# A change to a kernel

A Trainium2 kernel in Tile. Each change is traced through the code before it is run; then its result is given, and at the end why.

## The kernel

This version passes the check below. Parts that the changes do not touch are left out, as marked.

~~~python
from contextlib import ExitStack
import concourse.bass as bass
import concourse.tile as tile
from concourse import mybir
from concourse._compat import with_exitstack
F32 = mybir.dt.float32
BF16 = mybir.dt.bfloat16
I32 = mybir.dt.int32
U32 = mybir.dt.uint32
AF = mybir.ActivationFunctionType
ALU = mybir.AluOpType
AX = mybir.AxisListType
B, T, D, H, HD, LAT = 16, 128, 256, 16, 16, 32
P = 128
NS = 6
W3 = 3 * 4
VW = HD + 1
FF = 704
NFC = 6
HID = 1024
EPS = 1e-5
COLS = [
# ... lines 23 to 25 left out
ROWS = [
# ... lines 27 to 29 left out
NADD = 3 * 512 + 2 * H * VW + D
BIASES = [
# ... lines 32 to 36 left out
NB = 896 + H * VW + D
def _places(parts):
    at, out = 0, {}
    for name, n in parts:
        out[name] = slice(at, at + n)
        at += n
    return out, at
COL, NCOL = _places(COLS)
ROW, NROW = _places(ROWS)
ARRAYS = [
# ... lines 47 to 58 left out
class Clock:
    def __init__(self):
        self.free = dict(PE=0.0, V=0.0, S=0.0, GP=0.0, Q=1.0)
        self.wrote, self.read = {}, {}
        self.mode = self.table = None
        self.last = 0.0
        self.kept = set()
        self.fresh = {}
    def wait(self, out, ins):
        begin = max(self.free["PE"], self.read.get(self.key(out), ("", 0.0))[1] + 0.06)
        return max((self.wrote.get(self.key(i), ("", 0.0))[1] + 0.06 for i in ins), default=0.0) - begin
    @staticmethod
    def key(ap):
        t = getattr(ap, "tensor", None)
        return getattr(t, "name", None) if t is not None else getattr(ap, "name", None)
    def run(self, eng, out, ins, cost, after=0.0):
        at = self.free[eng]
        k = self.key(out)
        for by, when in (self.wrote.get(k, (eng, 0.0)), self.read.get(k, (eng, 0.0))):
# ... lines 78 to 86 left out
        self.last = max(self.last, end + after)
    def load(self, out, size, small=False):
        self.free["Q"] += size * P / (0.28e6 if not small else 0.1e6)
        self.wrote[self.key(out)] = ("Q", self.free["Q"] + 2.0)
    def ends(self, ap):
        return float("inf") if self.key(ap) in self.kept else self.done(ap)
    def done(self, ap):
        return max(t.get(self.key(ap), ("", 0.0))[1] for t in (self.wrote, self.read))
def _cols(ap):
    n = 1
    for s in ap.shape[1:]:
        n *= s
    return n
class Timed:
    def __init__(self, clock, name, engine):
        self._c, self._n, self._e = clock, name, engine
        self.engine = engine.engine
        self.filler = None
    def fill(self, out, ins):
        bank = self._c.fresh.pop(Clock.key(out), None)
        if bank is None or self.filler is None:
            return
        lhsT, rhs = self.filler
        cost = 512 / 2400.0 * 1.04
        for _ in range(int(0.7 * self._c.wait(out, ins) / cost)):
            self._c.run("PE", bank, (), cost, 0.17)
            self._e.matmul(bank, lhsT=lhsT, rhs=rhs, start=True, stop=True)
    def _cost(self, op, out, ins, silu=False):
        n = max([_cols(out)] + [_cols(i) for i in ins])
        if self._n == "PE":
# ... lines 117 to 129 left out
        if self._n == "S":
            cost = 0.175 + n * 0.00081 + 0.09 * columns
            if op == "activation":
                table = "silu" if silu else "exp"
                if table != self._c.table:
                    cost += 1.28
                    self._c.table = table
            return cost, 0.0
        if self._n == "V":
            if op == "reciprocal":
                return 0.16 + n * 0.0062, 0.0
            if any("ps" in str(Clock.key(i)) for i in ins) or op in ("tensor_reduce", "bn_stats"):
                return 0.15 + n / 960.0, 0.0
            if op in ("tensor_scalar", "tensor_copy") and not columns:
# ... lines 144 to 150 left out
    def __getattr__(self, op):
        f = getattr(self._e, op)
        def call(*args, **kw):
            aps = [v for v in list(args) + list(kw.values()) if hasattr(v, "dtype") and hasattr(v, "shape")]
            if self._n == "PE":
                self.fill(aps[0], aps[1:])
            cost, after = self._cost(op, aps[0], aps[1:], AF.Silu in args)
            self._c.run(self._n, aps[0], aps[1:], cost, after)
            return f(*args, **kw)
        return call
@with_exitstack
def decoder_kernel(ctx: ExitStack, tc: tile.TileContext, a: dict, out: bass.AP):
    nc = tc.nc
    clock = Clock()
    V, S, PE, GP = (
        Timed(clock, n, e) for n, e in (("V", nc.vector), ("S", nc.scalar), ("PE", nc.tensor), ("GP", nc.gpsimd))
    )
    const = ctx.enter_context(tc.tile_pool(name="const", bufs=1))
    own = ctx.enter_context(tc.tile_pool(name="own", bufs=1))
    wk = ctx.enter_context(tc.tile_pool(name="wk", bufs=2))
    sm = ctx.enter_context(tc.tile_pool(name="sm", bufs=4))
    ps_s = ctx.enter_context(tc.tile_pool(name="ps_s", bufs=1, space=bass.MemoryType.PSUM))
    ps_p = ctx.enter_context(tc.tile_pool(name="ps_p", bufs=4, space=bass.MemoryType.PSUM))
    turns = {}
    def turn(name, n):
        turns[name] = turns.get(name, -1) + 1
        return turns[name] % n
    rings = {}
    size = {}
    opened = []
    def ring(pool, tag, bufs, shape, dtype, name):
        t = pool.tile(shape, dtype, tag=tag, name=name, bufs=bufs)
        held = rings.setdefault(tag, [])
        size[tag] = bufs
        opened.append(t)
        clock.kept.add(clock.key(t))
        if len(held) >= bufs:
            old = min(held, key=clock.ends)
            held.remove(old)
            clock.read[Clock.key(t)] = ("", clock.done(old))
        held.append(t)
        return t
    def mine(s, tag, shape, name, dtype=F32):
        return ring(own, f"{tag}{s}", 1, shape, dtype, name)
    w = {}
    def load(name, queue, shape=None, src=None):
        w[name] = const.tile(list(shape or a[name].shape), F32, tag=name, name=name)
        queue.dma_start(out=w[name], in_=a[name] if src is None else src)
        clock.load(w[name], 4 * _cols(w[name]))
    def load_heads(name, at=0, n=H, queue=nc.sync):
        if name not in w:
            w[name] = const.tile([P, 2, a[name].shape[2] // 2], F32, tag=name, name=name)
        src = a[name][:, :, 32 * at : 32 * (at + n)].rearrange("p k (h d) -> p k h d", d=32)
        for kc in range(2):
            queue.dma_start(
                out=w[name][:, kc, HD * at : HD * (at + n)].rearrange("p (h d) -> p h d", d=HD),
                in_=src[:, kc, :, :HD],
            )
            clock.load(w[name], 4 * HD * n, True)
    incoming = {}
    def load_input(b):
        s = b % NS
        t = mine(s, f"x{turn(f'x{s}', 2)}_", [P, 2, P], f"xT_in_{b}")
        nc.sync.dma_start(out=t, in_=a["xT"][:, :, b * T : (b + 1) * T])
        if b < 3:
            clock.load(t, 8 * P)
        else:
            arrives(t)
        incoming[b] = t
    def arrives(t):
        clock.wrote[clock.key(t)] = ("Q", max(clock.free["PE"], clock.free["Q"]) + 2.5)
    def raw(pool, tag, shape, src, queue, **kw):
        t = pool.tile(list(shape), F32, tag=tag, name=f"raw_{tag}", **kw)
        queue.dma_start(out=t, in_=src)
        clock.load(t, 4 * _cols(t))
        return t
    ctx.enter_context(tc.manual_schedule(engines={PE.engine, V.engine, S.engine, GP.engine, nc.sync.engine}))
    load("cols", nc.scalar)
    load("w_qkv", nc.sync, (P, 2, 2 * D), a["w_qkv"][:, :, : 2 * D])
    for name in ("w_q2l", "w_q2l_p"):
        load(name, nc.scalar)
    load_input(0)
    for name in ("cosT", "sinT", "w_kv2l", "w_kv2l_p", "w_wqk"):
        load(name, nc.sync)
    raw_v = raw(wk, "e", (P, 2, D), a["w_qkv"][:, :, 2 * D :], nc.scalar, bufs=4)
    brow = own.tile([P, NB - 896], F32, tag="A3", name="brow")
    GP.memset(brow, 0.0)
    for g in range(4):
        n = 512 if g < 3 else NB - 896
        nc.scalar.dma_start(
            out=brow[32 * g : 32 * g + 3, :n], in_=a["rows"][:, 512 * g : 512 * g + n].partition_broadcast(3)
        )
    clock.load(brow, 4 * 512 * 12 // P, True)
    raw_l2o = raw(own, "C3", (P, 4 * VW), a["w_l2o"], nc.sync)
    load_input(1)
    raws = {"w_gate": [], "w_up": []}
    for name, at, tag, n in (
        ("w_gate", 0, "e", 2), ("w_gate", 2, "A", 2), ("w_gate", 4, "B", 2),
        ("w_up", 0, "C", 2), ("w_up", 2, "D", 2), ("w_up", 4, "t2", 2),
    ):
        src = a[name][:, at : at + n, :]
        if tag in ("e", "t2"):
            t = raw(wk, tag, (P, n, D), src, nc.sync, bufs=4 if tag == "e" else 3)
        else:
            t = raw(own, f"{tag}{NS - 1}", (P, n, D), src, nc.sync)
        raws[name] += [(t, i, at + i) for i in range(0, n, 2)]
        if at == 0 and name == "w_gate":
            load_input(2)
    load("w_cproj", nc.sync)
    for name in ("w_x0kv", "w_x0q", "blk"):
        load(name, nc.sync)
    cols = w["cols"]
    def col(name, i=0):
        s = COL[name].start + i
        return cols[:, s : s + 1]
    def row(name):
        at = ROW[name]
        return rows[:, at.start - NADD : at.stop - NADD]
    ident = const.tile([P, P], F32, tag="ident", name="ident")
    GP.memset(ident, 0.0)
    GP.affine_select(
        out=ident, in_=ident, compare_op=ALU.not_equal, fill=1.0, base=0, pattern=[[-1, P]], channel_multiplier=1
    )
    unit = const.tile([P, 32], F32, tag="unit", name="unit")
    V.tensor_reduce(unit, ident.rearrange("p (r i) -> p i r", i=32), AX.X, ALU.add)
    later = const.tile([P, 2], F32, tag="later", name="later")
    V.tensor_scalar(later[:, 0:1], unit[:, 0:1], 1.0, None, ALU.subtract)
    V.tensor_tensor(later[:, 1:2], later[:, 0:1], unit[:, 1:2], ALU.add)
    group = const.tile([P, 4], F32, tag="group", name="group")
    V.tensor_reduce(group, ident.rearrange("p (g i) -> p g i", i=32)[:, :, :3], AX.X, ALU.add)
    sel = const.tile([P, 4, P], BF16, tag="sel", name="sel")
    V.tensor_copy(sel, group.unsqueeze(2).to_broadcast([P, 4, P]))
    b1 = COL["b1"].start
    starts = {"qkv": 0, "x0q": COL["x0q"].start, "b1": b1, "b1b": b1 + 4}
    starts.update({(n, o): COL[n].start + o for n in ("a1q", "a1k2", "x1k") for o in range(2)})
    wides = {}
    for i, name in enumerate(starts):
        if i % 2 == 0:
            pair = own.tile([P, 2, P], F32, tag=("v", "y", "yT", "x0_", "x1_")[i // 2] + str(NS - 1), name="wide")
        wides[name] = pair[:, i % 2, :]
    def widen(name):
        at = starts[name]
        columns = cols[:, at : at + 8 : 2] if isinstance(name, tuple) else cols[:, at : at + 4]
        GP.tensor_copy(
            wides[name].rearrange("p (g i) -> p g i", i=32), columns.unsqueeze(2).to_broadcast([P, 4, 32])
        )
    widen("qkv")
    ones3 = const.tile([P, P], BF16, tag="ones3", name="ones3")
    GP.memset(ones3, 1.0)
    ident_b = const.tile([P, P], BF16, tag="ident_b", name="ident_b")
    GP.tensor_copy(ident_b, ident)
    wqk_b = const.tile([P, 1], F32, tag="wqk_b", name="wqk_b")
    GP.tensor_scalar(wqk_b, col("wqk"), LAT**-0.5, None, ALU.mult)
    causal = const.tile([P, 5, 64], BF16, tag="causal", name="causal")
    for i in range(0, 5, 2):
        n = min(2, 5 - i)
        cm = wk.tile([P, 2, 64], F32, tag="bd", name="cm", bufs=1)
# ... lines 308 to 314 left out
    maxima = [const.tile([P, 4, 32], BF16, tag=f"maxima{i}", name=f"maxima{i}") for i in range(2)]
# ... lines 316 to 318 left out
    half = const.tile([P, 1], F32, tag="half", name="half")
    GP.memset(half, -0.5)
    pick = const.tile([P, 4], BF16, tag="pick", name="pick")
    pick_f = const.tile([P, 4], F32, tag="pick_f", name="pick_f")
    V.tensor_reduce(pick_f, unit[:, :W3].rearrange("p (i c) -> p c i", c=4), AX.X, ALU.add)
    V.tensor_copy(pick, pick_f)
    terms = const.tile([P, 1], F32, tag="terms", name="terms")
    V.tensor_scalar(terms, unit[:, 0:1], -998244352.0, None, ALU.mult)
    for i, term in ((1, -1753088.0), (2, -2560.0)):
        V.scalar_tensor_tensor(terms, unit[:, i : i + 1], term, terms, ALU.mult, ALU.add)
    parity, parity_half = (const.tile([P, 2], F32, tag=n, name=n) for n in ("parity", "parity_half"))
    for o in range(2):
        V.tensor_reduce(
            parity[:, o : o + 1], ident.rearrange("p (g o d) -> p o g d", o=2, d=HD)[:, o], AX.XY, ALU.add
        )
    dense = [const.tile([P, P], F32, tag=f"dense{o}", name=f"dense{o}") for o in range(2)]
# ... lines 335 to 342 left out
    strict = const.tile([P, P], F32, tag="strict", name="strict")
# ... lines 344 to 348 left out
    rows = const.tile([P, NROW - NADD], F32, tag="rows", name="rows")
    nc.gpsimd.dma_start(out=rows, in_=a["rows"][:, NADD:].partition_broadcast(P))
    clock.load(rows, 4 * (NROW - NADD))
    l2o = own.tile([P, H * VW], F32, tag="B3", name="l2o")
    nc.gpsimd.dma_start(out=l2o, in_=a["rows"][:, ROW["l2o"]].partition_broadcast(P))
    clock.load(l2o, 4 * H * VW)
    def psum(pool, tag, shape, name, dtype=F32):
        t = ring(pool, tag, 4, [P, 512], F32, "ps_" + name)
        clock.fresh[Clock.key(t)] = t[:, :]
        if dtype != F32:
            t = t.bitcast(dtype)
        n = 1
        for s in shape:
            n *= s
        v = t[:, :n]
        if len(shape) == 2:
            v = v.rearrange("p (a b) -> p a b", b=shape[1])
        elif len(shape) == 3:
            v = v.rearrange("p (a b c) -> p a b c", b=shape[1], c=shape[2])
        return v
    def bank(shape, name, dtype=F32):
        return psum(ps_p, "p", shape, name, dtype)
    def work(tag, bufs, shape, name, dtype=F32):
        return ring(wk, tag, bufs, shape, dtype, name)
    now = []
    def small(n, tag, name):
        return ring(sm, f"{tag}{now[-1].s}", 1, [P, n], F32, name)
    def three_terms(dst, src, n):
        left = src
        for i in range(2):
            t = work("silu", 1, [P, n], "term", BF16)
            S.copy(t, left)
            to = dst if i == 1 else work("fC", 1, [P, n], "left")
            V.scalar_tensor_tensor(to, t, later[:, i : i + 1], left, ALU.mult, ALU.add)
            left = to
    bts = [
        (at, const.tile([P, n], BF16, tag=f"bt{at}", name=f"bt{at}"))
        for at, n in ((0, P), (P, 3 * P), (4 * P, 3 * P), (7 * P, NB - 7 * P))
    ]
    def bt(at, n):
        first, t = [i for i in bts if i[0] <= at][-1]
        return t[:, at - first : at - first + n]
    def bias_block(p, name, spread):
        if spread:
            for o in range(2):
                PE.matmul(p, lhsT=wides[name, o], rhs=dense[o], start=(o == 0), stop=(o == 1))
        else:
            PE.matmul(p, lhsT=wides[name], rhs=ident, start=True, stop=True)
    def bias_blocks(*blocks):
        at, n = blocks[0][0], len(blocks)
        p = bank((n, P), f"bias_{at}")
        for i, (_, name, spread) in enumerate(blocks):
            bias_block(p[:, i, :], name, spread)
        t = work("t2", 3, [P, n * P], f"bias_{at}")
        S.copy(t, p)
        three_terms(bt(at, n * P), t, n * P)
    bias_blocks((0, "qkv", False))
    PE.filler = (ident_b, ones3.unsqueeze(1).to_broadcast([P, 4, P]))
    place = {name: (g, c, n) for name, g, c, n in BIASES}
    three_terms(bt(896, NB - 896), brow, NB - 896)
    g, c, n = place["a1p"]
    twice = bt(c, n)[32 * g : 32 * g + 32, :]
    GP.tensor_scalar(twice, twice, 2.0, None, ALU.mult)
    bl = const.tile([P, H * VW], BF16, tag="bl", name="bl")
    def bias_row(p, name, waits=()):
        PE.fill(p, waits)
        if name == "l2o":
            g, src = 0, bl
        else:
            g, c, n = place[name]
            src = bt(c, n)
        PE.matmul(p, lhsT=sel[:, g, :], rhs=src, start=True, stop=False)
    def moments(h, name):
        yield "V", h
        st = small(6, "bnst", f"st_{name}")
        V.bn_stats(st, h)
        mv = small(2, "bnmv", f"mv_{name}")
        V.bn_aggr(mv, st)
        yield "GP", mv
        t = small(3, "rstd", f"rstd_{name}")
        GP.tensor_scalar(t[:, 0:1], mv[:, 1:2], EPS, None, ALU.add)
        r = t[:, 1:2]
        GP.tensor_tensor(r, t[:, 0:1], half, ALU.pow)
        return mv[:, 0:1], r, t[:, 2:3]
    def layernorm(dst, h, name):
        m, r, mr = yield from moments(h, name)
        GP.tensor_scalar(mr, m, r, -1.0, ALU.mult, ALU.mult)
        yield "S", mr, h
        S.activation(dst, h, AF.Identity, bias=mr, scale=r)
    def layernorm_affine(dst, h, g, shift, name):
        m, r, _ = yield from moments(h, name)
        yield "V", m
        V.scalar_tensor_tensor(h, h, m, row(g), ALU.subtract, ALU.mult)
        yield "V", r, shift, h
        V.scalar_tensor_tensor(dst, h, r, shift, ALU.mult, ALU.add)
    xs = {}
    def new_x(b, s, name):
        k = turn(f"x{s}", 2)
        return mine(s, f"x{k}_", [P, D], f"x_{name}_{b}")
    def transposed(src, n_chunks, dst, name):
        yield "PE", "p", src
        t = bank((n_chunks, P), f"tr_{name}")
        for i in range(n_chunks):
            PE.transpose(t[:, i, :], src[:, i * P : (i + 1) * P], ident)
        yield "S", t
        S.copy(dst, t)
    def project(p, weight, rhs, bias):
        PE.fill(p, [rhs])
        g, c, n = place[bias]
        PE.matmul(p, lhsT=bt(c, P), rhs=sel[:, g : g + n // P, :], start=True, stop=False)
        for c in range(p.shape[1]):
            for kc in range(2):
                PE.matmul(
                    p[:, c, :], lhsT=weight[:, kc, c * P : (c + 1) * P], rhs=rhs[:, kc, :], start=False,
                    stop=(kc == 1 and c == p.shape[1] - 1),
                )
    def product(p, lhsT, weight, name):
        bias_row(p, name, [lhsT])
        n = lhsT.shape[1]
        for c in range(n):
            PE.matmul(p, lhsT=lhsT[:, c, :], rhs=weight[:, c, :], start=False, stop=(c == n - 1))
    def by_groups(ss, lhsT, rhs, start, stop):
        for c in range(4):
            for r in range(4):
                PE.matmul(ss[:, r, c, :], lhsT=lhsT(r, c), rhs=rhs(r, c), start=start, stop=stop and c == 3)
    def quad(name):
        t = ring(ps_s, "s", 1, [P, 4, 512], F32, "ps_" + name)
        clock.fresh[Clock.key(t)] = t[:, 0, :]
        return t.rearrange("p r (c n) -> p r c n", n=P)
    def by_parity(dst, p):
        for o in range(2):
            S.activation(dst[:, 2 * o : 2 * o + 2, :], p, AF.Identity, scale=parity[:, o : o + 1])
    def attention(b, s, q, k, v, masked, name):
        nq = q.shape[1]
        pairs = nq == 2
        rs = [slice(32 * r, 32 * r + 32) for r in range(4)]
        def begin(ss, transposed_):
            for g in range(4 if masked is None else 0):
                for r in range(4):
                    at = 96 + 32 * (r - g)
                    PE.matmul(
                        ss[rs[g], r, :, :], lhsT=ident_b[rs[r], rs[r]],
                        rhs=causal[rs[r], at : at + P].unsqueeze(1).to_broadcast([32, 4, P]), start=True, stop=False,
                    )
            for r in range(4):
                if masked is not None:
                    m = masked[32 * r : 32 * r + 3, :]
                    o = ones3[32 * r : 32 * r + 3, :]
                    PE.matmul(
                        ss[:, r], lhsT=m if transposed_ else o,
                        rhs=(o if transposed_ else m).unsqueeze(1).to_broadcast([3, 4, P]), start=True, stop=False,
                    )
        yield "PE", "quad", "mx", q, k
        ss = quad(f"s_{name}")
        begin(ss, False)
        by_groups(ss, lambda r, c: q[rs[r], c % nq, :], lambda r, c: k[rs[r], c, :], False, True)
        yield "V", ss
        nm = small(16, "nm", f"nm_{name}")
        V.tensor_reduce(nm, ss.rearrange("p r c n -> p (r c) n"), AX.X, ALU.max, negate=True)
        nm = nm.rearrange("p (r c) -> p r c", c=4)
        mx = spare.pop(0)
        left = small(16, "left", f"left_{name}").rearrange("p (r c) -> p r c", c=4)
        V.tensor_copy(mx[:, :, 0:4], nm)
        V.tensor_tensor(left, nm, mx[:, :, 0:4], ALU.subtract)
        V.tensor_copy(mx[:, :, 4:8], left)
        V.tensor_tensor(mx[:, :, 8:12], left, mx[:, :, 4:8], ALU.subtract)
        yield "PE", "p", mx
        t = bank((P,), f"tm_{name}", BF16)
        PE.transpose(t, mx.rearrange("p r c -> p (r c)"), ident_b)
        release("mx", [mx])
        spare.append(mx)
        yield "S", "mT", t
        mT = work("mT", 2, [P, P], f"mT_{name}", BF16)
        S.copy(mT, t)
        yield "PE", "quad", "e", mT
# ... lines 524 to 528 left out
        for c in range(4):
            for r in range(4):
                PE.matmul(st[:, r, c, :], lhsT=k[rs[r], c, :], rhs=q[rs[r], c % nq, :], start=masked is None, stop=False)
            for r in range(4):
                PE.matmul(
                    st[:, r, c, :], lhsT=pick[w3[r], c : c + 1].to_broadcast([W3, P]), rhs=mT[w3[r], :],
                    start=False, stop=masked is None or c == 3,
                )
        pair = [work("e", 4, [P, 2, 4, P], f"e_{name}_{i}") for i in range(2)]
        for i in range(2):
            yield "S", st, *pair
# ... lines 540 to 556 left out
        release("e", pair)
        yield "S", "t2", yp
        ys = work("t2", 3, [P, 4, P], f"ys_{name}")
        S.copy(ys, yp)
        yield "PE", "p", ys
# ... lines 562 to 574 left out
    def with_bias(b, s, name, tag):
        t = mine(s, tag, [P, D], f"xb_{name}_{b}")
        GP.tensor_tensor(t, xs[b], row(name), ALU.add)
        return t
    def features(y, s, name):
        yT = mine(s, "yT", [P, 2, P], f"yT_{name}")
        yield from transposed(y, 2, yT, name)
        return yT
    def out_proj(yT, weight, bias, residual, s, name):
        yield "PE", "p", yT
        p = bank((D,), f"op_{name}")
        product(p, yT, weight, bias)
        yield "V", p
        h = mine(s, "yT", [P, D], f"h_{name}")
        V.tensor_tensor(h, p, residual, ALU.add)
        return h
    def to_grid(dst, src, n, size, top, least, magic, low, name):
        width = n * size
        lock = "fC" if width > D else "fc"
        yield "V", lock, src
        st = work(lock, 1, [P, width], f"fc_{name}")
        s3 = src.rearrange("p (n s) -> p n s", s=size)
        am, sc, rc = (ring(sm, k + lock, 1, [P, n], F32, f"{k}_{name}") for k in ("am", "sc", "rc"))
        V.tensor_reduce(am, s3, AX.X, ALU.max, apply_absolute_value=True)
# ... lines 599 to 602 left out
        yield "V", rc, sc, st
        xn = dst
        x3 = xn.rearrange("p (n s) -> p n s", s=size)
        V.tensor_tensor(x3, s3, rc.unsqueeze(2).to_broadcast([P, n, size]), ALU.mult)
        yield "V", xn, sc, st
        V.tensor_scalar(st.bitcast(U32), xn.bitcast(U32), 0x7F800000, None, ALU.bitwise_and)
        V.tensor_scalar(st, st, 1.0, magic, ALU.max, ALU.mult)
        if low is None:
            yield "S", "silu", xn, st, sc
            ab = work("silu", 1, [P, width], f"ft_{name}")
            S.activation(ab, xn, AF.Abs)
            yield "V", ab, st, sc
            V.scalar_tensor_tensor(xn, ab, -(2.0**-23), xn, ALU.mult, ALU.add)
        yield "V", xn, st, sc
        V.tensor_tensor(xn, xn, st, ALU.add)
        V.tensor_tensor(xn, xn, st, ALU.subtract)
        yield "V", xn, sc, st
        V.tensor_tensor(
            dst.rearrange("p (n s) -> p n s", s=size), x3, sc.unsqueeze(2).to_broadcast([P, n, size]), ALU.mult
        )
    def fp4(dst, src, width, name):
        yield from to_grid(dst, src, width // 16, 16, 6.0, 1e-12, 1.5 * 2.0**22, 1.0 - 2.0**-23, name)
    def fp6(dst, src, width, name):
        yield from to_grid(dst, src, width // 32, 32, 7.5, 1e-30, 1.5 * 2.0**20, None, name)
    wv = const.tile([P, 2, H * VW], F32, tag="wv", name="wv")
    def fold_values():
        yield "PE", "p"
        t = bank((4, P), "fold_t")
        for kc in range(2):
            for oc in range(2):
                PE.transpose(t[:, 2 * kc + oc, :], raw_v[:, kc, oc * P : (oc + 1) * P], ident)
        yield "S", t
        vT = own.tile([P, 4, P], F32, tag="B4", name="fold_vT")
        S.copy(vT, t)
        yield "PE", "p"
        t = bank((P,), "fold_k")
        PE.transpose(t, w["w_kv2l"], ident)
        kT = own.tile([P, P], F32, tag="D4", name="fold_kT")
        S.copy(kT, t)
        yield "PE", "p"
        p = bank((4 * VW,), "fold_m")
        PE.matmul(p, lhsT=kT, rhs=raw_l2o, start=True, stop=True)
        m = own.tile([P, 8 * VW], F32, tag="A4", name="fold_md")
        GP.memset(m, 0.0)
        S.copy(m[:64, : 4 * VW], p[:64, :])
        S.copy(m[64:, 4 * VW :], p[64:, :])
        yield "PE", "p2", "fC", "silu"
        for kc in range(2):
            p = bank((H * VW,), f"fold_w{kc}")
            for oc in range(2):
                PE.matmul(
                    p[:, oc * 8 * VW : (oc + 1) * 8 * VW], lhsT=vT[:, 2 * kc + oc, :], rhs=m, start=True, stop=True
                )
            S.copy(wv[:, kc, :], p)
        p = bank((H * VW,), "fold_b")
        for oc in range(2):
            PE.matmul(
                p[:, oc * 8 * VW : (oc + 1) * 8 * VW], lhsT=col("qkv", 4 + oc).to_broadcast([P, P]), rhs=m,
                start=True, stop=False,
            )
            for i in range(2):
                at = (2 * oc + i) * 4 * VW
                PE.matmul(
                    p[:, at : at + 4 * VW], lhsT=col("kv2l").to_broadcast([P, P]), rhs=raw_l2o, start=False, stop=(i == 1)
                )
        V.tensor_tensor(l2o, p, l2o, ALU.add)
        three_terms(bl, l2o, H * VW)
        release("wv", [bl, wv])
    def later_biases():
        for blocks in (
            ((128, "x0q", False), (256, "a1q", True), (384, "a1k2", True)),
            ((512, "x1k", True), (640, "b1", False), (768, "b1b", False)),
        ):
            yield "PE", "p", "t2", "fC", "silu"
            bias_blocks(*blocks)
        release("bt", [t for _, t in bts])
    def values(s, name):
        v = mine(s, "v", [P, H * VW + HD], f"v_{name}")
        GP.memset(v[:, H * VW :], 0.0)
        return v
    def l0_attn(b, s):
        if b not in incoming:
            load_input(b)
        xT = incoming[b]
        xs[b] = new_x(b, s, "in")
        nc.sync.dma_start(out=xs[b], in_=a["x"][b])
        yield "PE", "p", xT
        p = bank((4, P), f"qk_{b}")
        project(p, w["w_qkv"], xT, "qkv")
        qk = mine(s, "A", [P, 4, P], f"qk_{b}")
        yield "S", p
        S.copy(qk, p)
        cos = w["cosT"].unsqueeze(1).to_broadcast([P, 4, P])
        sin = w["sinT"].unsqueeze(1).to_broadcast([P, 4, P])
        q = mine(s, "B", [P, 4, P], f"q0_{b}")
        k = mine(s, "C", [P, 4, P], f"k0_{b}")
        rot = mine(s, "D", [P, 4, P], f"rot_{b}")
        yield "PE", "quad", qk
        ps = quad(f"lat_{b}")
        PE.fill(ps, [qk])
        parts = [(x + y, x, y, 2 * j) for j, x in enumerate(("q2l", "kv2l")) for y in ("", "_p")]
        for i, (name, _, _, at) in enumerate(parts):
            for c in range(2):
                for r in range(4):
# ... lines 707 to 710 left out
                    )
        for j, dst in ((0, rot), (2, k)):
            yield "V", "t22", ps
            ro = [work("t2", 3, [P, 4, P], f"rope{i}_{j}_{b}") for i in range(2)]
            for i, tab in enumerate((cos, sin)):
                V.scalar_tensor_tensor(ro[i], ps[:, :, j + i, :], col(parts[j + i][0]), tab, ALU.add, ALU.mult)
            yield "GP", *ro, *([ps] if j == 0 else [])
            GP.tensor_tensor(dst, ro[0], ro[1], ALU.add)
        yield "PE", "p", rot
        p = bank((4, P), f"qfk_{b}")
        PE.matmul(p, lhsT=w["w_wqk"], rhs=rot, start=True, stop=True)
        yield "S", p
        S.activation(q, p, AF.Identity, bias=wqk_b, scale=LAT**-0.5)
        yield "PE", "p", "wv", xT
        p = bank((H * VW,), f"v0_{b}")
        product(p, xT, wv, "l2o")
        yield "S", p
        v = values(s, f"a0_{b}")
        S.copy(v[:, : H * VW], p)
        y = yield from attention(b, s, q, k, v, None, f"a0_{b}")
        yield "PE", "bt", y
        yT = yield from features(y, s, f"a0_{b}")
        h = yield from out_proj(yT, w["w_cproj"], "cproj", xs[b], s, f"a0_{b}")
        xs[b] = new_x(b, s, "a0")
        yield from layernorm(xs[b], h, f"a0_{b}")
    def context(b, s, name):
        t = mine(s, "ctx", [P, 2, P], f"ctx_{name}_{b}")
        nc.sync.dma_start(out=t, in_=a["ctxT"][:, :, b * T : (b + 1) * T])
        arrives(t)
        return t
    def l0_xattn(b, s, ctx_):
# ... lines 742 to 747 left out
        xT = yield from features(xs[b], s, f"x0_{b}")
        yield "PE", "p2", kv, xT
        p2 = bank((2, P), f"x0m_{b}")
        for c in range(2):
            PE.matmul(
                p2[:, c, :], lhsT=kv[:, c * P : (c + 1) * P], rhs=kv[:, D + c * P : D + (c + 1) * P],
                start=True, stop=True,
            )
        p = bank((2, P), f"x0q_{b}")
        project(p, w["w_x0q"], xT, "x0q")
        yield "S", p, p2
        qT = mine(s, "B", [P, 2, P], f"x0q_{b}")
        S.copy(qT, p)
        yield "V", "bd", p2
        bd = work("bd", 1, [P, 2, P], f"bd_{b}")
        V.tensor_tensor(bd, p2, w["blk"].unsqueeze(1).to_broadcast([P, 2, P]), ALU.mult)
        yield "PE", "p", bd, qT
        p3 = bank((2, P), f"x0a_{b}")
        for c in range(2):
            PE.matmul(p3[:, c, :], lhsT=qT[:, c, :], rhs=bd[:, c, :], start=True, stop=True)
        yield "V", p3
        h = mine(s, "yT", [P, D], f"h_x0_{b}")
        V.tensor_tensor(h, p3.rearrange("p a b -> p (a b)"), xs[b], ALU.add)
        xb = with_bias(b, s, "x0b", "y")
        z = mine(s, "C", [P, D], f"z_x0_{b}")
        yield from layernorm_affine(z, h, "x0g", xb, f"x0i_{b}")
        xs[b] = new_x(b, s, "x0")
        yield from layernorm(xs[b], z, f"x0_{b}")
    gu = const.tile([P, 2, 2, FF], F32, tag="gu", name="gu")
    down = const.tile([P, NFC, D], F32, tag="down", name="qw_down")
    wf = const.tile([P, 2, D], F32, tag="qw_f1", name="qw_f1")
    def quantised_weights():
        yield ("V",)
        downs = []
        for which, name in enumerate(("w_gate", "w_up")):
            for t, i, j in raws[name]:
                q = t[:, i : i + 2, :].rearrange("p j d -> p (j d)")
                yield from fp4(q, q, 2 * D, f"{name}_{j}")
                yield "PE", "p"
                p = bank((4, P), f"wt_{name}_{j}")
                for jj in range(2):
                    for kc in range(2):
                        PE.transpose(p[:, 2 * kc + jj, :], q[:, jj * D + kc * P : jj * D + (kc + 1) * P], ident)
                n = min(2 * P, FF - j * P)
                yield "S", p
                for kc in range(2):
                    S.copy(
                        gu[:, which, kc, j * P : j * P + n],
                        p[:, 2 * kc : 2 * kc + 2, :].rearrange("p j n -> p (j n)")[:, :n],
                    )
            for at, n in ((0, 384), (384, 320)):
                q = mine(NS - 1, "ABCD"[len(downs)], [P, n], f"raw_down_{which}_{at}")
                nc.sync.dma_start(out=q, in_=a["w_down"][:, which, at : at + n])
                downs.append((which, at // P, n, q))
        for j, f0, n, q in downs:
            yield from fp4(q, q, n, f"down_{j}_{f0}")
            yield "PE", "p"
            t = bank((3, P), f"wt_down_{j}_{f0}")
            for f in range(3):
                m = min(P, n - f * P)
                PE.transpose(t[:m, f, :], q[:, f * P : f * P + m], ident)
            yield "S", t
            if f0 == 0:
                S.copy(down[:, 0:3, j * P : (j + 1) * P], t)
            else:
                S.copy(down[:, 3:5, j * P : (j + 1) * P], t[:, 0:2, :])
                S.copy(down[:64, 5, j * P : (j + 1) * P], t[:64, 2, :])
        release("gu", [gu, down])
        release("place", [gu])
        for j in range(2):
            yield "V", "t2"
            q = work("t2", 3, [P, D], f"raw_f1_{j}")
            nc.sync.dma_start(out=q, in_=a["w_f1"][:, j, :])
            arrives(q)
# ... lines 822 to 824 left out
    def l0_ffn(b, s):
# ... lines 826 to 831 left out
        for j in range(2):
            cs = slice(j * w2, (j + 1) * w2)
            yield "PE", "p2", qT
            pg, pu = (bank((w2,), f"{n}_{b}_{j}") for n in ("pg", "pu"))
            for which, p in enumerate((pg, pu)):
                for kc in range(2):
                    PE.matmul(p, lhsT=qT[:, kc, :], rhs=gu[:, which, kc, cs], start=(kc == 0), stop=(kc == 1))
            yield "S", "silu", pg, pu
            si = work("silu", 1, [P, w2], f"silu_{b}_{j}")
            S.activation(si, pg, AF.Silu)
            yield "V", si, pu
# ... lines 843 to 860 left out
        r = mine(s, "yT", [P, D], f"h_f0_{b}")
        V.tensor_tensor(r, p, xs[b], ALU.add)
        xs[b] = new_x(b, s, "f0")
        yield from layernorm(xs[b], r, f"f0_{b}")
    def l1_attn(b, s):
# ... lines 866 to 885 left out
        for o in range(2):
            GP.tensor_scalar(
                ka[:, 2 * o : 2 * o + 2, :], ka[:, 2:4, :], parity_half[:, o : o + 1], parity_half[:, o : o + 1],
                ALU.mult, ALU.add,
            )
        v = values(s, f"a1_{b}")
# ... lines 892 to 907 left out
        for c in range(4):
            for r in range(4):
                PE.matmul(ss[:, r, c, :], lhsT=ka[rs[r], c, :], rhs=qa[rs[r], c % 2, :], start=True, stop=True)
        pair = [work("e", 4, [P, 2, 4, P], f"maT_{b}_{i}") for i in range(2)]
        yield "V", ss, *pair
        V.tensor_tensor(
# ... lines 914 to 927 left out
        for i in range(2):
            PE.matmul(p[:, i, :], lhsT=y[:, i * P : (i + 1) * P], rhs=ident, start=(i == 0), stop=False)
        for i in range(2):
            for o in range(2):
# ... lines 932 to 944 left out
    def l1_xattn(b, s, ctx_):
        yield "V", "mi"
        mi = work("mi", 2, [P, P], f"mi_{b}", I32)
        nc.sync.dma_start(out=mi, in_=a["mask"][:, b * T : (b + 1) * T].partition_broadcast(P))
        q = mine(s, "B", [P, 2, P], f"x1q_{b}")
        k = mine(s, "C", [P, 4, P], f"x1k_{b}")
        arrives(mi)
        yield "V", "mb", mi
        mb = work("mb", 2, [P, P], f"mb_{b}")
        V.tensor_scalar(mb, mi, 0.0, None, ALU.not_equal)
        mr = mine(s, "mr", [P, P], f"mr_{b}", BF16)
# ... lines 956 to 974 left out
        S.activation(q, p, AF.Identity, scale=HD**-0.5)
# ... lines 976 to 982 left out
        for i in range(2):
# ... lines 984 to 986 left out
            yield "S", p
            ff.append(mine(s, "AD"[i], [P, 4, P], f"ff{i}_{b}"))
            S.activation(ff[i], p, AF.Relu)
        xb = with_bias(b, s, "be2", "B")
# ... lines 991 to 993 left out
        for c in range(8):
            PE.matmul(p, lhsT=ff[c // 4][:, c % 4, :], rhs=w["w_2"][:, c, :], start=False, stop=(c == 7))
        yield "V", p
        h = mine(s, "yT", [P, D], f"h_ff_{b}")
        V.tensor_tensor(h, p, t, ALU.add)
        z = mine(s, "y", [P, D], f"z_x1_{b}")
        yield from layernorm_affine(z, h, "g2", xb, f"x1j_{b}")
        xs[b] = new_x(b, s, "x1")
        yield from layernorm(xs[b], z, f"x1_{b}")
    def l1_ffn(b, s):
        yield "V", xs[b]
        if b + NS < B:
            load_input(b + NS)
        q = mine(s, "y", [P, D], f"f1q_{b}")
        yield from fp6(q, xs[b], D, f"f1_{b}")
        qT = yield from features(q, s, f"f1_{b}")
        h = yield from out_proj(qT, wf, "f1", xs[b], s, f"f1_{b}")
        y = mine(s, "y", [P, D], f"out_{b}")
        yield from layernorm(y, h, f"f1_{b}")
        nc.sync.dma_start(out=out[b], in_=y)
    def stages(b, s):
        ctx_ = context(b, s, "")
        yield from l0_attn(b, s)
        yield from l0_xattn(b, s, ctx_)
        yield from l0_ffn(b, s)
        yield from l1_attn(b, s)
        yield from l1_xattn(b, s, ctx_)
        yield from l1_ffn(b, s)
        release(f"place{s}", [xs[b]])
    places = {"quad": ("s", 1), "p": ("p", 1), "p2": ("p", 2), "t2": ("t2", 1), "t22": ("t2", 2)}
    places.update((tag, (tag, 1)) for tag in ("fc", "fC", "silu", "bd", "mT", "mi", "mb"))
    free = {"e": [0.0, 0.0], "mx": [0.0, 0.0], "gu": [], "wv": [], "bt": []}
    for s in range(NS):
        free[f"place{s}"] = [0.0] if s < NS - 1 else []
    def release(name, tiles):
        if name == "place":
            name = f"place{NS - 1}"
        at = max(clock.done(t) for t in tiles)
        free[name].extend([at] * (B if name in ("gu", "wv", "bt") else 1))
    class Run:
        def __init__(self, age, s, gen, need):
            self.age, self.s, self.gen, self.need, self.ready, self.held = age, s, gen, need, 0.0, []
        def start(self):
            at = clock.free[self.need[0]]
            tiles = [clock.wrote.get(clock.key(n), ("", 0.0))[1] + 0.06 for n in self.need[1:] if not isinstance(n, str)]
            at = max([at] + (tiles or [self.ready]))
            for n in self.need[1:]:
                if not isinstance(n, str):
                    continue
                if n in places:
                    tag, k = places[n]
                    held = sorted(clock.ends(t) for t in rings.get(tag, []))
                    if len(held) == size.get(tag):
                        at = max(at, held[k - 1])
                elif not free[n]:
# ... lines 1049 to 1053 left out
            return at
        def step(self):
            for n in self.need[1:]:
                if isinstance(n, str) and n in free:
                    free[n].remove(min(free[n]))
            clock.last = 0.0
            now[:] = [self]
            self.need = next(self.gen, None)
            self.ready = clock.last
            named = [clock.key(n) for n in (self.need or ())[1:] if not isinstance(n, str)]
            was = self.held + opened
            self.held = [t for t in was if clock.key(t) in named]
            clock.kept.difference_update({clock.key(t) for t in was} - set(named))
            opened.clear()
    for name, at in (("w_a1qk", 0), ("w_a1qk", H), ("w_a1k2", 0)):
        load_heads(name, at)
    load("w_a1p", nc.sync)
    for name in ("w_x1q", "w_x1k"):
        load_heads(name)
    for name in ("w_x1v", "w_x1o", "w_1", "w_2"):
        load(name, nc.sync)
    runs = [
        Run(-1, NS, fold_values(), ("PE",)), Run(0.7, NS, later_biases(), ("PE",)),
        Run(0.5, NS, quantised_weights(), ("V",)),
    ]
    opened.clear()
    clock.kept.clear()
    for b in range(B):
        runs.append(Run(b, b % NS, stages(b, b % NS), ("PE", f"place{b % NS}")))
    while runs:
        able = [(r.start(), r.age, r) for r in runs]
        able = [r for r in able if r[0] is not None]
        first = min(r[0] for r in able)
        run = min((r for r in able if r[0] <= first), key=lambda r: (not r[2].held, round(r[2].ready / 3), r[1]))[2]
        run.step()
        if run.need is None:
            runs.remove(run)
def _arrays(i):
    import numpy as np
    f = np.float32
    def split(m):
        return np.ascontiguousarray(m.reshape(-1, P, m.shape[1]).transpose(1, 0, 2))
    def heads32(m):
        o = np.zeros((H, 32) + m.shape[1:], f)
        o[:, :HD] = m.reshape((H, HD) + m.shape[1:])
        return o.reshape((512,) + m.shape[1:])
    def diag(m, n, times=1):
        r, c = m.shape
        o = np.zeros((n * r, n * c), f)
        for k in range(n):
            o[k * r : (k + 1) * r, k * c : (k + 1) * c] = m
        return np.concatenate([o] * times, 0)
    def ones17(m, one):
        o = np.full(m.shape[:-1] + (H, VW), one, f)
        o[..., :HD] = m.reshape(m.shape[:-1] + (H, HD))
        return o.reshape(m.shape[:-1] + (H * VW,))
# ... lines 1110 to 1117 left out
    cosT = np.tile(np.cos(ang).T, (4, 1)).astype(f)
    sinT = np.tile((np.sin(ang) * sign).T, (4, 1)).astype(f)
# ... lines 1120 to 1124 left out
    cols = {
        "qkv": L0["c_attn_b"].reshape(6, P).T,
        "q2l": np.tile(L0["q2l_b"], 4)[:, None], "q2l_p": np.tile(L0["q2l_b"][swap], 4)[:, None],
        "kv2l": np.tile(L0["kv2l_b"], 4)[:, None], "kv2l_p": np.tile(L0["kv2l_b"][swap], 4)[:, None],
        "wqk": np.tile(L0["wqk_b"], 4)[:, None],
# ... lines 1130 to 1134 left out
    rows = {
        "l2o": ones17(np.tile(L0["l2o_b"], H), 1.0), "cproj": L0["cproj_b"],
# ... lines 1137 to 1140 left out
    def pad(m):
        o = np.zeros((NFC * P, m.shape[1]), f)
        o[:FF] = m
        return split(o)
    l2o = np.zeros((LAT, VW), f)
    l2o[:, :HD] = L0["l2o_w"].T
    wa = A1["w_attn"]
    out = {
# ... lines 1149 to 1155 left out
        "w_kv2l": diag(L0["kv2l_w"].T, 4, 2), "w_kv2l_p": diag(L0["kv2l_w"][swap].T, 4, 2),
        "w_wqk": diag(L0["wqk_w"].T, 4), "w_l2o": diag(l2o, 4), "w_cproj": split(L0["cproj_w"].T),
        "w_x0q": split(X0["Wq"].T), "w_x0kv": split(np.concatenate([X0["Wk"], X0["Wv"]], 0).T),
        "w_gate": pad(i["L0_ffn_w_gate"]), "w_up": pad(i["L0_ffn_w_up"]), "w_down": split(i["L0_ffn_w_down"]),
# ... lines 1160 to 1167 left out
def kernel(**inputs):
# ... lines 1169 to 1173 left out
    host = _arrays({k: _np.asarray(v) for k, v in inputs.items()})
    nc = _bacc.Bacc("TRN2", target_bir_lowering=False, num_devices=1)
    arrays, args = {}, {}
    for name, shape in ARRAYS:
# ... lines 1178 to 1180 left out
        args[name] = nc.dram_tensor(f"in_{name}_dram", v.shape, _mybir.dt.from_np(v.dtype), kind="ExternalInput").ap()
    res = nc.dram_tensor("out_0_dram", (B, T, D), F32, kind="ExternalOutput").ap()
# ... lines 1183 to 1187 left out
~~~

## The check

Each version is built for the chip and then run in the instruction-level simulator with its race detector on. The run must end, and the outputs must be finite and agree with the reference within bounds. A version can fail by a data race, a semaphore race, a deadlock, NaN or inf, wrong values, a read of memory that it has not written, or a refusal by the build. The simulator fills memory that was never written with NaN and refuses most reads of bytes that still belong to an earlier tile. Tile gives a tile its slot at its first write; tiles of one tag take their slots in the order in which the code first writes them, while other ready work may be reordered; a deadlock over slots is found when the kernel is built.

## Change 1, to the kernel above

~~~diff
--- before.py
+++ after.py
@@ -244,6 +244,7 @@
     raw_l2o = raw(own, "C3", (P, 4 * VW), a["w_l2o"], nc.sync)
     load_input(1)
     raws = {"w_gate": [], "w_up": []}
+    early = []
     for name, at, tag, n in (
         ("w_gate", 0, "e", 2), ("w_gate", 2, "A", 2), ("w_gate", 4, "B", 2),
         ("w_up", 0, "C", 2), ("w_up", 2, "D", 2), ("w_up", 4, "t2", 2),
@@ -251,6 +252,7 @@
         src = a[name][:, at : at + n, :]
         if tag in ("e", "t2"):
             t = raw(wk, tag, (P, n, D), src, nc.sync, bufs=4 if tag == "e" else 3)
+            early.append((tag, 4 if tag == "e" else 3, t))
         else:
             t = raw(own, f"{tag}{NS - 1}", (P, n, D), src, nc.sync)
         raws[name] += [(t, i, at + i) for i in range(0, n, 2)]
@@ -376,9 +378,11 @@
     def three_terms(dst, src, n):
         left = src
         for i in range(2):
+            yield ("S", "silu", left) if i == 1 else ("S", "silu", "fC", left)
             t = work("silu", 1, [P, n], "term", BF16)
+            to = dst if i == 1 else work("fC", 1, [P, n], "left")
             S.copy(t, left)
-            to = dst if i == 1 else work("fC", 1, [P, n], "left")
+            yield "V", t, left, to
             V.scalar_tensor_tensor(to, t, later[:, i : i + 1], left, ALU.mult, ALU.add)
             left = to
     bts = [
@@ -396,16 +400,20 @@
             PE.matmul(p, lhsT=wides[name], rhs=ident, start=True, stop=True)
     def bias_blocks(*blocks):
         at, n = blocks[0][0], len(blocks)
+        yield "PE", "p"
         p = bank((n, P), f"bias_{at}")
         for i, (_, name, spread) in enumerate(blocks):
             bias_block(p[:, i, :], name, spread)
+        yield "S", "t2", p
         t = work("t2", 3, [P, n * P], f"bias_{at}")
         S.copy(t, p)
-        three_terms(bt(at, n * P), t, n * P)
-    bias_blocks((0, "qkv", False))
+        yield from three_terms(bt(at, n * P), t, n * P)
+    for _ in bias_blocks((0, "qkv", False)):
+        pass
     PE.filler = (ident_b, ones3.unsqueeze(1).to_broadcast([P, 4, P]))
     place = {name: (g, c, n) for name, g, c, n in BIASES}
-    three_terms(bt(896, NB - 896), brow, NB - 896)
+    for _ in three_terms(bt(896, NB - 896), brow, NB - 896):
+        pass
     g, c, n = place["a1p"]
     twice = bt(c, n)[32 * g : 32 * g + 32, :]
     GP.tensor_scalar(twice, twice, 2.0, None, ALU.mult)
@@ -637,23 +645,27 @@
         yield "PE", "p"
         t = bank((P,), "fold_k")
         PE.transpose(t, w["w_kv2l"], ident)
+        yield "S", t
         kT = own.tile([P, P], F32, tag="D4", name="fold_kT")
         S.copy(kT, t)
         yield "PE", "p"
         p = bank((4 * VW,), "fold_m")
         PE.matmul(p, lhsT=kT, rhs=raw_l2o, start=True, stop=True)
+        yield "S", p
         m = own.tile([P, 8 * VW], F32, tag="A4", name="fold_md")
         GP.memset(m, 0.0)
         S.copy(m[:64, : 4 * VW], p[:64, :])
         S.copy(m[64:, 4 * VW :], p[64:, :])
-        yield "PE", "p2", "fC", "silu"
         for kc in range(2):
+            yield "PE", "p"
             p = bank((H * VW,), f"fold_w{kc}")
             for oc in range(2):
                 PE.matmul(
                     p[:, oc * 8 * VW : (oc + 1) * 8 * VW], lhsT=vT[:, 2 * kc + oc, :], rhs=m, start=True, stop=True
                 )
+            yield "S", p
             S.copy(wv[:, kc, :], p)
+        yield "PE", "p"
         p = bank((H * VW,), "fold_b")
         for oc in range(2):
             PE.matmul(
@@ -665,16 +677,16 @@
                 PE.matmul(
                     p[:, at : at + 4 * VW], lhsT=col("kv2l").to_broadcast([P, P]), rhs=raw_l2o, start=False, stop=(i == 1)
                 )
+        yield "V", p
         V.tensor_tensor(l2o, p, l2o, ALU.add)
-        three_terms(bl, l2o, H * VW)
+        yield from three_terms(bl, l2o, H * VW)
         release("wv", [bl, wv])
     def later_biases():
         for blocks in (
             ((128, "x0q", False), (256, "a1q", True), (384, "a1k2", True)),
             ((512, "x1k", True), (640, "b1", False), (768, "b1b", False)),
         ):
-            yield "PE", "p", "t2", "fC", "silu"
-            bias_blocks(*blocks)
+            yield from bias_blocks(*blocks)
         release("bt", [t for _, t in bts])
     def values(s, name):
         v = mine(s, "v", [P, H * VW + HD], f"v_{name}")
@@ -789,6 +801,7 @@
                     for kc in range(2):
                         PE.transpose(p[:, 2 * kc + jj, :], q[:, jj * D + kc * P : jj * D + (kc + 1) * P], ident)
                 n = min(2 * P, FF - j * P)
+                clock.kept.discard(clock.key(t))
                 yield "S", p
                 for kc in range(2):
                     S.copy(
@@ -1078,6 +1091,10 @@
     ]
     opened.clear()
     clock.kept.clear()
+    for tag, n, t in early:
+        rings.setdefault(tag, []).append(t)
+        size[tag] = n
+        clock.kept.add(clock.key(t))
     for b in range(B):
         runs.append(Run(b, b % NS, stages(b, b % NS), ("PE", f"place{b % NS}")))
     while runs:
~~~

### Trace

1. The hunks, in order.
   - `early = []`, then `early.append((tag, 4 if tag == "e" else 3, t))`: records the raw tiles of tags `e` (w_gate 0) and `t2` (w_up 4).
   - `three_terms` becomes a generator with two yields per term. The `fC` tile call moves above `S.copy(t, left)`. Tags are `silu` and `fC`, one slot each.
   - `bias_blocks` becomes a generator with yields for `p` and `t2`. The prologue drains it with `for _ in ...: pass`, and does the same for the `brow` terms.
   - `fold_values` is cut into more steps and loses its single `"p2", "fC", "silu"` claim.
   - `later_biases` uses `yield from`.
   - `quantised_weights` gains `clock.kept.discard(clock.key(t))`.
   - Before the batch runs are added, the early tiles enter `rings`, `size` and `kept`.

2. How tiles are protected. In `ring`, every new tile's key goes into `clock.kept`, so `ends` gives infinity. In `step`, `kept` loses each tile of `was = self.held + opened` that the next need does not name. A miss could let another run take a slot whose last reader is issued later, which under a manual order is a slot deadlock when that reader waits behind the blocked write.

3. `three_terms`, trip i = 0. The yield `("S", "silu", "fC", left)` claims both tags and names `left`, which is the bias tile of tag `t2`. The next step opens `t` and `to` and copies. `yield "V", t, left, to` names all three. V then writes `to` from `t` and `left`.
   Trip i = 1: `left` is the `fC` tile and `("S", "silu", left)` names it. The old `t` drops out, since V has already issued its last read. A new `t` is made, `to = dst`, and `yield "V", t, left, to` names the needed tiles. The final V issues, and the following yield or the generator's end frees them. Every live ring tile is named at every yield.

4. Is anything unwritten read because `to` is made before `S.copy`? The tile call takes no slot; the slot comes at V's write. `to` is written whole by `V.scalar_tensor_tensor(to, t, later[:, i : i + 1], left, ...)` before trip 1 copies from it. Operands and shapes are as before: BF16 `t`, `n` columns.

5. `bias_blocks` and the prologue. `yield "PE", "p"` precedes the bank; `yield "S", "t2", p` names the bank; the `t2` tile is named by the first yield of `three_terms`. In the prologue the loops run to exhaustion, so the instructions appear in the old order on each engine, without a gap for another run. `opened.clear()` and `clock.kept.clear()` follow later, and only afterwards are the early tiles added. The generator body cannot stay unrun: both calls are iterated, and the others use `yield from`.

6. `fold_values`. `kT`, `vT`, `m` are plain `own.tile` calls outside the rings and cannot be evicted from them. Banks: `yield "S", t` names fold_k; `yield "S", p` names fold_m and each fold_w; `yield "V", p` names fold_b. Trip kc = 0 and kc = 1 each claim one `p`, write 272 columns, and copy to `wv[:, kc, :]`. `release("wv", [bl, wv])` still comes last.

7. Could batch 4 or 3 want A4, B4, D4, C3 or B3 while fold's tiles in those places still have unissued readers? More yields widen that window, so it needs times. Batches 3 and up call `arrives(t)`, which puts xT at max(PE, Q) + 2.5. Q has all the weights loaded before the runs in it by then: w_1 and w_2 alone are about 3.7 each, and the five `load_heads` calls about 2.6 each, making roughly 45 in all. Fold's inputs (raw_v, raw_l2o, w_kv2l) sit at roughly 10. Fold's matmul steps are short PE and S pieces that start at those times, and the loop takes the minimum start.
   The late reader is l2o (B3) in `three_terms`, which must get `fC` from the fp4 runs. Between two fp4 calls, quantisation passes through a PE and an S step, during which `fC` is not kept, so fold's S start is earliest there. The old code also waited for `fC` before reading l2o. The margin is tens of microseconds on the model's clock; `run`, `start` and `to_grid` are partly unseen, so this is an estimate.

8. Can the split claims form a cycle? After trip 0, the holder has `fC` and wants `silu`. Who holds `silu` and wants `fC`? In `to_grid`, `silu` is claimed only where `low is None`, which is fp6 with 32-wide groups; l1's call has width D and so holds `fc`. `l0_ffn` takes `silu` for `si`, and the next yield is `"V", si, pu`; the rest is left out. A second `three_terms` claims both tags together, so it holds neither while it waits. No cycle in the printed lines.

9. The `t2` ring. Held is [bias_0, raw_t2], size 3, raw_t2 infinite. `later_biases` may hold one slot while it waits for `fC` and `silu`; a rope claim `t22` then waits for it. Quantisation yields `fC` between blocks and wants `t2` only at the raw_f1 loads, after w_up 4 has been discarded from `kept`. So the bias run proceeds and rope follows. Two non-raw slots satisfy `held[1]`. An attention `ys` holds `t2` and wants `p`, while a bias bank holds `p` and wants `t2`; stalling needs all four banks in such waits, and the printed flow gives no such state.

10. The discard. It comes after the four transposes, which are the last reads of `t` through `q`. Within that loop `t` is still the raw tile; it is rebound only in the later down loop. For tags A5 to D5 the key is not in `kept`, and discard is harmless. The early tiles never enter `opened` after the clear, so only this line frees them.

11. The `e` ring gets gate 0 only; raw_v has tag `e` as well and stays untracked. raw_v's reads are fold's first PE step, age -1, well before two attention pairs. Both raws may share the key `raw_e`, which affects estimated times only. Claims for `e` go through `free["e"]`, still two entries. The wides in place 5 are read by `later_biases` PE steps, while place 5 opens only at `release("place", [gu])`, after ten fp4 blocks.

12. Weighing. Values are unchanged: same operations and operands, in reordered interleaving that Tile synchronises. The only open route is a slot deadlock. The riskiest new access is the deferred read of l2o in B3, closed by `arrives(t)` putting batch 3 behind all the weight loads made before the runs. The forecast is a pass, with deadlock as the remainder.

Verdict before the run: it passes the check (chance of passing: 80 in 100).

### Result

The version passed the check. It also gave the right result on a Trainium2 chip.

## Why change 1 passed

A near version deadlocked:

~~~text
DeadlockException: Deadlock detected!
Tile ps_lat_1_463 (needed by I-464, InstMatmult from kernel.py::159) is waiting for a slot of tag 's' of pool 'ps_s' (bufs=1); all of that tag's slots are held by ps_lat_0_362.
Tile rope1_2_0_452 (needed by I-454, InstTensorScalarPtr from kernel.py::159) is waiting for a slot of tag 't2' of pool 'wk' (bufs=3); all of that tag's slots are held by bias_512_448, raw_t2_119, rope0_2_0_451.
Tile raw_down_0_0_626 (needed by I-627, InstDMACopy from kernel.py::810) is waiting for a slot of tag 'A5' of pool 'own' (bufs=1); all of that tag's slots are held by raw_A5_111.
[cut]
~~~

From that version to this one:

~~~diff
--- before.py
+++ after.py
@@ -245,4 +245,5 @@
     load_input(1)
     raws = {"w_gate": [], "w_up": []}
+    early = []
     for name, at, tag, n in (
         ("w_gate", 0, "e", 2), ("w_gate", 2, "A", 2), ("w_gate", 4, "B", 2),
@@ -252,4 +253,5 @@
         if tag in ("e", "t2"):
             t = raw(wk, tag, (P, n, D), src, nc.sync, bufs=4 if tag == "e" else 3)
+            early.append((tag, 4 if tag == "e" else 3, t))
         else:
             t = raw(own, f"{tag}{NS - 1}", (P, n, D), src, nc.sync)
@@ -800,4 +802,5 @@
                         PE.transpose(p[:, 2 * kc + jj, :], q[:, jj * D + kc * P : jj * D + (kc + 1) * P], ident)
                 n = min(2 * P, FF - j * P)
+                clock.kept.discard(clock.key(t))
                 yield "S", p
                 for kc in range(2):
@@ -1089,4 +1092,8 @@
     opened.clear()
     clock.kept.clear()
+    for tag, n, t in early:
+        rings.setdefault(tag, []).append(t)
+        size[tag] = n
+        clock.kept.add(clock.key(t))
     for b in range(B):
         runs.append(Run(b, b % NS, stages(b, b % NS), ("PE", f"place{b % NS}")))
~~~

The easiest place to break was the three-slot `t2` ring. `yield from three_terms(...)` now keeps a bias tile alive across steps while `raw_t2` still waits for quantisation. Rope's `"t22"` needs two slots, so the model has to count the raw tile. `rings.setdefault(tag, []).append(t)` with `clock.kept.add(clock.key(t))` does that: with raw and bias both at infinity, `held[k - 1]` for k = 2 is infinite, and rope waits for the bias tile.

The near version lacks those lines. Its message shows `t2` full with `bias_512_448`, `raw_t2_119` and `rope0_2_0_451`, while `rope1_2_0_452` wants a fourth slot. The w_up read that would free the raw tile is written after the `raw_down_0_0_626` load, itself stuck behind `raw_A5_111`. Likely Vector's in-order queue closes the cycle: the fp4 work and the later bias steps stand behind I-454. `ps_lat_1_463` is a consequence.

The kernel before the change also left `raw_t2` uncounted. There `bias_blocks` issued as one step, so no bias tile stayed open when rope claimed two slots.

The discard after the last transposes is what lets the raw slot count as free again; its absence alone was not run. The rule comes from the code and the message: under a manual order, a slot claim must count every tile of that tag whose last reader is not yet issued and would wait behind the blocked write, unless enough slots are left without counting it.

The trace in hindsight. Step 9 decided it: it puts `raw_t2` in the held list at infinity and makes the `"t22"` claim wait while the bias tile is open, the very state named in the near version's message. Step 10 rightly adds that only the discard frees the early tiles. Step 12 ranks the l2o read in B3 as the riskiest access, although the near version's run points to `t2`. Step 7 is an estimate: its total of roughly 45 uses shapes and a row count not printed, and it says `run`, `start` and `to_grid` are partly unseen. Step 8 leans on part of `l0_ffn` that is left out. The result settles their doubts for this build's order only.

To carry over. When a step that opened and finished a tile is split across yields under a hand-kept slot model, check that the model counts every tile still holding a slot of that tag, including those loaded outside the model, and stops counting it after its last read.
